# A change to a kernel

A Trainium2 kernel in raw Bass. Each change is traced through the code before it is run; then its result is given, and at the end why.

## The inputs

From the reference program:

~~~python
kernel_name = 'mk_dlrm_tower_d1_rec_r8_d5a166'
~~~

The reference program's inputs, by name, type and shape:

~~~text
dense_ctx: float32 [512, 16]
ids: int32 [512, 40]
tbl_0: float32 [125000, 64]
tbl_1: float32 [1000, 64]
tbl_2: float32 [1000, 64]
tbl_3: float32 [1250, 64]
tbl_4: float32 [1000, 64]
tbl_5: float32 [125000, 64]
tbl_6: float32 [12500, 64]
tbl_7: float32 [12500, 64]
tbl_8: float32 [12500, 64]
tbl_9: float32 [125000, 64]
tbl_10: float32 [12500, 64]
tbl_11: float32 [1000, 64]
tbl_12: float32 [1000, 64]
tbl_13: float32 [12500, 64]
tbl_14: float32 [1250, 64]
tbl_15: float32 [1250, 64]
tbl_16: float32 [1000, 64]
tbl_17: float32 [1000, 64]
tbl_18: float32 [1000, 64]
tbl_19: float32 [1250, 64]
tbl_20: float32 [12500, 64]
tbl_21: float32 [1000, 64]
tbl_22: float32 [1250, 64]
tbl_23: float32 [1250, 64]
tbl_24: float32 [1250, 64]
tbl_25: float32 [1250, 64]
tbl_26: float32 [1250, 64]
tbl_27: float32 [12500, 64]
tbl_28: float32 [1000, 64]
tbl_29: float32 [1250, 64]
tbl_30: float32 [1000, 64]
tbl_31: float32 [1000, 64]
tbl_32: float32 [1000, 64]
tbl_33: float32 [1250, 64]
tbl_34: float32 [1250, 64]
tbl_35: float32 [1250, 64]
tbl_36: float32 [1250, 64]
tbl_37: float32 [1250, 64]
tbl_38: float32 [1250, 64]
tbl_39: float32 [1000, 64]
W_top1: float32 [796, 512]
b_top1: float32 [512]
W_top2: float32 [512, 256]
b_top2: float32 [256]
W_top3: float32 [256, 1]
L0_rec_W: float32 [780, 64, 64]
~~~

## The kernel

This version passes the check below.

~~~python
from contextlib import ExitStack
import numpy as np
import concourse.bass as bass
from concourse import mybir
F32 = mybir.dt.float32
F32R = mybir.dt.float32r
I32 = mybir.dt.int32
ALU = mybir.AluOpType
ACT = mybir.ActivationFunctionType
P = 128
B, F, D = 512, 40, 64
BT = B // P
NPAIR = F // 2
ND = 16
N1, N2 = 512, 256
SEL_ROWS = 32
BANK_TILES = 64
CHUNK_STEPS = 8
SLOTS = 2 * CHUNK_STEPS
RAW, HL, STAT = 3, 2, 3
XB = 3
TR = 125
PICKED = [19, 17, 15]
UNITS = 3
UB, PB = 3, 4
ROW_GROUPS = 8
ROW_SETS = [(12, 14, 16, 18), (8, 9, 10, 11)]
ROW_FIRST_BLOCK = 9
ROW_SPACING = 4
POOL_CHUNKS_EVERY = 1
PLACE_AT_ONCE = 1
ROW_SLACK = 1
POOL_FROM, POOL_TAKES, POOL_EVERY = 66, 1, 2
class Step:
    def __init__(self, k, tiles):
        self.k, self.tiles = k, tiles
        self.group = self.i = self.w = self.pairs = None
        self.on_pool = False
def plan():
    weights, groups, earliest = [], 0, 0
    for k in reversed(range(NPAIR)):
        def pair_step(m):
            return Step(k, [(2 * k + c, (2 * m, 2 * m + 1), ("pair", m)) for c in range(2)])
        ms = [m for m in reversed(range(k + 1, NPAIR)) if k % 2 or m != k + 1]
        sets = [s for s in ROW_SETS if k <= ROW_FIRST_BLOCK and s[0] > k]
        while ms:
            n = len(weights)
            if sets and groups < ROW_GROUPS and n % CHUNK_STEPS <= ROW_SLACK and n >= earliest:
                for i, m in enumerate(sets.pop(0)):
                    ms.remove(m)
                    weights.append(pair_step(m))
                    weights[-1].group, weights[-1].i = groups, i
                for st in weights[n:]:
                    st.pairs = [s.tiles[0][2][1] for s in weights[n:]]
                groups, earliest = groups + 1, n + 4 * ROW_SPACING - 1
            else:
                kept = [m for s in sets for m in s] if groups < ROW_GROUPS else []
                m = next((m for m in ms if m not in kept), ms[0])
                sets = [s for s in sets if m not in s]
                ms.remove(m)
                weights.append(pair_step(m))
        if k % 2:
            weights.append(Step(k, [(2 * k + 1, (2 * k - 1, 2 * k), ("odd", k // 2))]))
        else:
            m = k + 1
            weights.append(Step(k, [(2 * k, (2 * m, 2 * m + 1), ("pair", m)),
                                    (2 * k + 1, (2 * k, 2 * m), ("even", k // 2))]))
    assert groups == ROW_GROUPS
    steps, rows, since = [], [], ROW_SPACING
    for w, st in enumerate(weights):
        st.w = w
        if st.group is not None:
            rows.append(st)
        else:
            steps.append(st)
            since += 1
        if rows and since >= ROW_SPACING:
            steps.append(rows.pop(0))
            since = 1
    steps += rows
    n = 0
    for s, st in enumerate(steps):
        if st.group is None and s >= POOL_FROM and all(kind[0] == "pair" for _, _, kind in st.tiles):
            st.on_pool = n % POOL_EVERY < POOL_TAKES
            n += 1
    return weights, steps
WEIGHTS, STEPS = plan()
NS = len(STEPS)
TILES = [(s, c) for s, st in enumerate(STEPS) if st.group is None for c in range(len(st.tiles))]
NT = len(TILES)
NCHUNK = NS // CHUNK_STEPS
NROWBANK = ROW_GROUPS * 16 // P
NBANK = -(-NT // BANK_TILES)
NZ = NBANK + NROWBANK
LAST = NT - (NBANK - 1) * BANK_TILES
assert NS % CHUNK_STEPS == 0 and ROW_GROUPS * 16 % P == 0 and LAST % 3 == 0
assert NT * 2 + ROW_GROUPS * 16 == F * (F - 1) // 2
def z_index(bank):
    return bank if bank < NBANK - 1 else NZ - 1
def z_place(n):
    bank, i = divmod(n, BANK_TILES)
    q, across = (i % 4, 4) if bank < NBANK - 1 else (i % 3, 3)
    return bank, q, i // across
def z_groups():
    groups, n = [], 0
    while n < NT:
        w = 4 if n // BANK_TILES < NBANK - 1 else 3
        groups.append(list(range(n, n + w)))
        n += w
    return groups
GROUPS = z_groups()
def build(nc, dense_t, ids, ids_t, tables, w_pairs, w1_main, w1_last, w1_dense, b1, w2, b2, w3, out):
    with ExitStack() as ctx:
        def sb(name, shape, dt=F32):
            return ctx.enter_context(nc.sbuf_tensor(name, shape, dt))
        def ps(name, shape):
            return ctx.enter_context(nc.psum_tensor(name, shape, F32))
        def sem(name):
            return ctx.enter_context(nc.semaphore(name))
        idx = sb("idx", [P, BT, F], I32)
        rows = sb("rows", [P, F * BT * D])
        rows_v = rows[:, :].rearrange("p (k q c d) -> p k q c d", k=NPAIR, q=BT, c=2)
        V = sb("V", [P, NPAIR, B])
        VX = sb("VX", [P, 2, B])
        xs = sb("xs", [P, 2, 2, B], F32R)
        X = sb("X", [P, XB, 2, 2, B], F32R)
        wraw = sb("wraw", [P, RAW, SLOTS * D])
        wh = sb("wh", [P, HL, SLOTS * D], F32R)
        wl = sb("wl", [P, HL, SLOTS * D], F32R)
        wst = sb("wst", [P, STAT, SLOTS, 2 * D], F32R)
        prod = sb("prod", [P, PB, 2, B])
        row_prod = sb("row_prod", [P, 2, B])
        zT = sb("zT", [P, NZ, B])
        zb = zT[:, NBANK - 1:NBANK - 1 + NROWBANK].rearrange("p n (q z) -> p n q z", q=BT)
        ident = sb("ident", [P, P])
        sel = sb("sel", [P, 2 * SEL_ROWS - 2])
        b1_sb = sb("b1_sb", [P, N1 // P])
        b2_sb = sb("b2_sb", [P, N2 // P])
        w3_sb = sb("w3_sb", [P, N2 // P])
        y_sb = sb("y_sb", [1, B])
        w1_sb = rows[:, 0:(NZ - 1) * N1].rearrange("p (k n) -> p k n", k=NZ - 1)
        w1_end = sb("w1_end", [P, N1])
        w2_sb = wraw[:, NCHUNK % RAW, :].rearrange("p (k n) -> p k n", k=N1 // P)
        assert (NZ - 1) * N1 <= 6 * 2 * BT * D and N1 // P * N2 == SLOTS * D
        rows_k = rows[:, :].rearrange("p (k n) -> p k n", k=NPAIR)
        pool_prod = [rows_k[:, 17:NPAIR:2, :], rows_k[:, 13:16:2, :], rows_k[:, 6:8, :]]
        POOL_ROWS = 6
        assert not {6, 7, 13} & {m for s in ROW_SETS for m in s} and set(range(15, NPAIR, 2)) == set(PICKED)
        h1 = prod[:, 0:2].rearrange("p a c b -> p (a c) b")
        h2 = prod[:, 2]
        PER = {k: [tables[2 * k + c].shape[0] // TR for c in range(2)] for k in PICKED}
        RMAX = max(max(v) for v in PER.values())
        assert all(tables[2 * k + c].shape[0] == TR * PER[k][c] for k in PICKED for c in range(2))
        tab = rows[:, 0:2 * 2 * RMAX * D].rearrange("p (i c n) -> p i c n", i=2, c=2)
        idb = rows[:, 2 * 2 * RMAX * D:2 * 2 * RMAX * D + 4 * B].bitcast(I32).rearrange("p (i c b) -> p i c b", i=2, c=2)
        picked_under = -(-(4 * RMAX * D + 4 * B) // (2 * BT * D))
        one = zT[:, 0:2 * UNITS, :].rearrange("p (u c) b -> p u c b", c=2)
        row0 = sb("row0", [P, 2 * len(PICKED)])
        U = [ps(f"U{i}", [P, 2, B]) for i in range(UB)]
        zp = ps("zp", [P, B])
        T = ps("T", [P, B])
        ids_in = sem("ids_in")
        small_in = sem("small_in")
        w_mlp_in = sem("w_mlp_in")
        ident0, ident_ready = sem("ident0"), sem("ident_ready")
        sel0, sel_ready = sem("sel0"), sem("sel_ready")
        w1_zeroed = sem("w1_zeroed")
        rows_in = [sem(f"rows_in{k}") for k in range(NPAIR)]
        transposed = sem("transposed")
        v_saved, t_saved = sem("v_saved"), sem("t_saved")
        vx_in = sem("vx_in")
        x_low = sem("x_low")
        x_in = [sem(f"x_in{i}") for i in range(XB)]
        row0_ready = sem("row0_ready")
        table_in = [sem(f"table_in{i}") for i in range(2)]
        one_made, one_used = sem("one_made"), sem("one_used")
        raw_in = [sem(f"raw_in{i}") for i in range(RAW)]
        w_high, w_low, pool_w_low = sem("w_high"), sem("w_low"), sem("pool_w_low")
        w_placed = sem("w_placed")
        u_done = sem("u_done")
        mult_done = sem("mult_done")
        u_copied, pool_done = sem("u_copied"), sem("pool_done")
        row_mult, row_summed = sem("row_mult"), sem("row_summed")
        r_transposed, r_saved = sem("r_transposed"), sem("r_saved")
        z_done = sem("z_done")
        z_saved = sem("z_saved")
        h_done, h_saved = sem("h_done"), sem("h_saved")
        y_done, y_saved, y_out = sem("y_done"), sem("y_saved"), sem("y_out")
        last_step_of = {st.k: s for s, st in enumerate(STEPS)}
        first_step_of = {st.k: s for s, st in reversed(list(enumerate(STEPS)))}
        sum_steps = [s for s, st in enumerate(STEPS) if st.group is None]
        row_steps = [s for s, st in enumerate(STEPS) if st.group is not None]
        pool_steps = [s for s, st in enumerate(STEPS) if st.on_pool]
        dve_steps = [s for s in sum_steps if not STEPS[s].on_pool]
        row_number = {s: i for i, s in enumerate(row_steps)}
        pool_number = {s: i for i, s in enumerate(pool_steps)}
        dve_number = {s: i for i, s in enumerate(dve_steps)}
        last_step_of_chunk = {}
        for s, st in enumerate(STEPS):
            j = st.w // CHUNK_STEPS
            last_step_of_chunk[j] = max(s, last_step_of_chunk.get(j, 0))
        place_after = {max(CHUNK_STEPS * (j - 2) + 2, last_step_of_chunk.get(j - STAT, -1) + 1): j
                       for j in range(2, NCHUNK)}
        R_AT = 8
        order = [("T", NPAIR - 1), ("T", NPAIR - 2)]
        for s, st in enumerate(STEPS):
            if s == first_step_of[st.k]:
                order.append(("B", st.k))
                if st.k >= 2:
                    order.append(("T", st.k - 2))
            order.append(("U", s))
            for bank in range(NROWBANK):
                if s == min(NS - 1, row_steps[len(row_steps) // NROWBANK * (bank + 1) - 1] + R_AT):
                    order.append(("R", bank))
        units_before, made_before, n_units, n_made = {}, {}, 0, 0
        for k in PICKED:
            units_before[k], made_before[k] = n_units, n_made
            n_units += max(PER[k])
            n_made += sum(PER[k])
        step_of_tile = [s for s, _ in TILES]
        last_tile = {}
        for n, (s, c) in enumerate(TILES):
            last_tile[s] = n
        group_of_tile = {n: g for g, tiles in enumerate(GROUPS) for n in tiles}
        last_group_of_bank = {n // BANK_TILES: g for g, tiles in enumerate(GROUPS) for n in tiles}
        Z_LAG, POOL_LAG = 2, 5
        def summed_by(x):
            g = 0
            def due(s):
                if STEPS[s].on_pool:
                    return s + POOL_LAG <= x or pool_number[s] + len(pool_prod) <= sum(n <= x for n in pool_steps)
                return s + Z_LAG <= x or dve_number[s] + PB <= sum(n <= x for n in dve_steps)
            while g < len(GROUPS) and all(due(step_of_tile[n]) for n in GROUPS[g]):
                g += 1
            return g
        def wait_u_read(engine, s):
            if s in row_number:
                engine.wait_ge(row_mult, 2 * (row_number[s] + 1))
            elif s in pool_number:
                engine.wait_ge(u_copied, pool_number[s] + 1)
            else:
                engine.wait_ge(mult_done, dve_number[s] + 1)
        pool_chunks = [j for j in range(POOL_FROM // CHUNK_STEPS + 3, NCHUNK) if j % POOL_CHUNKS_EVERY == 0]
        dve_chunks = [j for j in range(NCHUNK) if j not in pool_chunks]
        def wait_w_low(engine, j):
            if j in pool_chunks:
                engine.wait_ge(pool_w_low, pool_chunks.index(j) + 1)
            else:
                engine.wait_ge(w_low, j + 1 - sum(i <= j for i in pool_chunks))
        def wait_low_placed(engine, j):
            if j >= HL:
                engine.wait_ge(w_placed, 4 * (j - HL + 1))
        def product_buffer(s):
            if s in pool_number:
                return pool_prod[pool_number[s] % len(pool_prod)]
            return prod[:, dve_number[s] % PB]
        def wait_summed(engine, s):
            if s in pool_number:
                n, steps = pool_number[s] - len(pool_prod), pool_steps
            else:
                n, steps = dve_number[s] - PB, dve_steps
            if n >= 0:
                engine.wait_ge(z_done, group_of_tile[last_tile[steps[n]]] + 1)
        def arrival(k):
            return NPAIR - 1 - k
        block = ctx.enter_context(nc.Block())
        @block.gpsimd
        def _(pool):
            def multiply(s):
                i, m = pool_number[s], STEPS[s].tiles[0][2][1]
                pool.wait_ge(u_copied, i + 1)
                pool.tensor_tensor(product_buffer(s), product_buffer(s),
                                   V[:, m:m + 1, :].broadcast_to([P, 2, B]), ALU.mult).then_inc(pool_done, 1)
            def split_low(j):
                pool.wait_ge(w_high, j + 1)
                wait_low_placed(pool, j)
                pool.tensor_tensor(wl[:, j % HL, :], wraw[:, j % RAW, :], wh[:, j % HL, :].bitcast(F32),
                                   ALU.subtract).then_inc(pool_w_low, 1)
            pool.memset(ident[:, :], 0.0).then_inc(ident0, 1)
            pool.wait_ge(ident0, 1)
            pool.affine_select(out=ident[:, :], in_=ident[:, :], compare_op=ALU.not_equal, fill=1.0, base=0,
                               pattern=[[-1, P]], channel_multiplier=1).then_inc(ident_ready, 1)
            for i, (k, c) in enumerate((k, c) for k in PICKED for c in range(2)):
                pool.iota(row0[0:TR, i:i + 1], [[0, 1]], base=0, channel_multiplier=PER[k][c],
                          allow_small_or_imprecise_dtypes=True).then_inc(row0_ready, 1)
            pool.wait_ge(ids_in, 16)
            for k in reversed(range(NPAIR)):
                if k in PICKED:
                    continue
                if k == picked_under - 1:
                    pool.wait_ge(one_used, n_units)
                for f in (2 * k, 2 * k + 1):
                    for q in range(BT):
                        pool.indirect_dma_start(rows_v[:, k, q, f % 2, :], None, tables[f],
                                                bass.IndirectOffsetOnAxis(ap=idx[:, q, f:f + 1], axis=0)
                                                ).then_inc(rows_in[k], 16)
            pool.memset(w1_end[0:96, :], 0.0).then_inc(w1_zeroed, 1)
            for s in range(POOL_FROM, NS):
                if s in pool_number:
                    multiply(s)
                if s % CHUNK_STEPS == 0 and s // CHUNK_STEPS + 2 in pool_chunks:
                    split_low(s // CHUNK_STEPS + 2)
        @block.sync
        def _(sp):
            def load_tables(k):
                i = PICKED.index(k)
                if i >= 2:
                    sp.wait_ge(one_used, units_before[PICKED[i - 1]])
                for c in range(2):
                    sp.dma_start(tab[0:TR, i % 2, c, 0:PER[k][c] * D],
                                 tables[2 * k + c].rearrange("(p r) d -> p (r d)", p=TR)).then_inc(table_in[i % 2], 16)
                sp.dma_start(idb[0:TR, i % 2], ids_t[2 * k:2 * k + 2, :].partition_broadcast(TR)
                             ).then_inc(table_in[i % 2], 16)
            load_tables(PICKED[0])
            sp.dma_start(idx[:, :, :], ids.rearrange("(q p) f -> p q f", p=P)).then_inc(ids_in, 16)
            def load_raw(j):
                if j >= RAW:
                    wait_w_low(sp, j - RAW)
                    sp.wait_ge(w_placed, 4 * (j - RAW + 1))
                sp.dma_start(wraw[:, j % RAW, :], w_pairs[j]).then_inc(raw_in[j % RAW], 16)
            def spread_pair(k):
                a = arrival(k)
                sp.wait_ge(t_saved, a + 1)
                sp.wait_ge(x_low, a + 1)
                if a >= XB:
                    sp.wait_ge(u_done, last_step_of[k + XB] + 1)
                for c in range(2):
                    for half in range(2):
                        sp.dma_start(X[half * D:(half + 1) * D, a % XB, c].bitcast(F32),
                                     xs[c * D:(c + 1) * D, a % 2].bitcast(F32)).then_inc(x_in[a % XB], 16)
            def place_pairs(l):
                sp.wait_ge(v_saved, arrival(2 * l) + 1)
                if 2 * l + 2 < NPAIR:
                    even = next(s for s in dve_steps if STEPS[s].tiles[-1][2] == ("even", l + 1))
                    sp.wait_ge(mult_done, dve_number[even] + 1)
                for i in range(2):
                    sp.dma_start(VX[0:D, i, :], V[i * D:(i + 1) * D, 2 * l, :]).then_inc(vx_in, 16)
                    sp.dma_start(VX[D:P, i, :], V[0:D, 2 * l + 1, :]).then_inc(vx_in, 16)
            for j in range(RAW):
                load_raw(j)
            load_tables(PICKED[1])
            sp.dma_start(b1_sb[:, :], b1).then_inc(small_in, 16)
            sp.dma_start(b2_sb[:, :], b2).then_inc(small_in, 16)
            sp.dma_start(w3_sb[:, :], w3).then_inc(small_in, 16)
            sp.dma_start(zT[96:96 + ND, NZ - 1, :], dense_t).then_inc(small_in, 16)
            load_raw(RAW)
            for what, x in order:
                if what == "T":
                    if x == PICKED[1]:
                        load_tables(PICKED[2])
                    spread_pair(x)
                if what == "B" and x % 2:
                    place_pairs(x // 2)
                if what == "U" and x % CHUNK_STEPS == 0 and x // CHUNK_STEPS + RAW + 1 < NCHUNK:
                    load_raw(x // CHUNK_STEPS + RAW + 1)
            sp.wait_ge(w1_zeroed, 1)
            sp.wait_ge(transposed, NPAIR)
            sp.dma_start(w1_sb, w1_main).then_inc(w_mlp_in, 16)
            for q in range(3):
                n = 2 * LAST // 3
                sp.dma_start(w1_end[32 * q:32 * q + n, :], w1_last[q]).then_inc(w_mlp_in, 16)
            sp.dma_start(w1_end[96:96 + ND, :], w1_dense).then_inc(w_mlp_in, 16)
            wait_w_low(sp, NCHUNK - RAW)
            sp.wait_ge(w_placed, 4 * (NCHUNK - RAW + 1))
            sp.dma_start(w2_sb, w2).then_inc(w_mlp_in, 16)
            sp.wait_ge(y_saved, 1)
            sp.dma_start(out.rearrange("b o -> o b"), y_sb[0:1, :]).then_inc(y_out, 16)
            sp.wait_ge(y_out, 16)
        @block.scalar
        def _(act):
            def split_high(j):
                act.wait_ge(raw_in[j % RAW], 16 * (j // RAW + 1))
                if j >= HL:
                    wait_w_low(act, j - HL)
                nc.scalar.copy(wh[:, j % HL, :], wraw[:, j % RAW, :]).then_inc(w_high, 1)
            def place(j, i):
                q, high = i % 2, i < 2
                if i == 0 and j >= STAT:
                    act.wait_ge(u_done, last_step_of_chunk[j - STAT] + 1)
                if i == 2:
                    wait_w_low(act, j)
                half = q if high else 1 - q
                part = wraw[:, j % RAW, :] if high else wl[:, j % HL, :].bitcast(F32)
                nc.scalar.copy(wst[half * D:(half + 1) * D, j % STAT, :, q * D:(q + 1) * D],
                               part[q * D:(q + 1) * D, :].rearrange("p (t e) -> p t e", e=D)).then_inc(w_placed, 1)
            def copy_u(s):
                act.wait_ge(u_done, s + 1)
                if pool_number[s] == 0:
                    act.wait_ge(transposed, arrival(POOL_ROWS) + 1)
                wait_summed(act, s)
                nc.scalar.copy(product_buffer(s), U[s % UB][:, :, :]).then_inc(u_copied, 1)
            def save_transposes(k):
                a = arrival(k)
                act.wait_ge(transposed, a + 1)
                nc.scalar.copy(V[:, k, :], T[:, :]).then_inc(v_saved, 1)
                if a >= 2:
                    act.wait_ge(x_in[(a - 2) % XB], 64 * ((a - 2) // XB + 1))
                nc.scalar.copy(xs[:, a % 2, 0, :], T[:, :]).then_inc(t_saved, 1)
            def save_z(bank):
                act.wait_ge(z_done, last_group_of_bank[bank] + 1)
                n = P if bank < NBANK - 1 else 96
                nc.scalar.copy(zT[0:n, z_index(bank), :], zp[0:n, :]).then_inc(z_saved, 1)
            for j in range(2):
                split_high(j)
            for j in range(2):
                for i in range(4):
                    place(j, i)
            saved, placing = 0, []
            for what, x in order:
                if what == "T":
                    save_transposes(x)
                elif what == "R":
                    act.wait_ge(r_transposed, x + 1)
                    nc.scalar.copy(zT[:, NBANK - 1 + x, :], T[:, :]).then_inc(r_saved, 1)
                elif what == "U":
                    if x in pool_number:
                        copy_u(x)
                    if x % CHUNK_STEPS == 0 and x // CHUNK_STEPS + 2 < NCHUNK:
                        split_high(x // CHUNK_STEPS + 2)
                    if x in place_after:
                        placing += [(place_after[x], i) for i in range(4)]
                    for _ in range(PLACE_AT_ONCE):
                        if placing:
                            place(*placing.pop(0))
                    while saved < NBANK - 1 and last_group_of_bank[saved] < summed_by(x):
                        save_z(saved)
                        saved += 1
            while saved < NBANK:
                save_z(saved)
                saved += 1
            act.wait_ge(small_in, 64)
            for n in range(N1 // P):
                act.wait_ge(h_done, n + 1)
                nc.scalar.activation(h1[:, n, :], U[n // 2][:, n % 2, :], ACT.Relu,
                                     bias=b1_sb[:, n:n + 1]).then_inc(h_saved, 1)
            for n in range(N2 // P):
                act.wait_ge(h_done, N1 // P + n + 1)
                nc.scalar.activation(h2[:, n, :], U[2][:, n, :], ACT.Relu,
                                     bias=b2_sb[:, n:n + 1]).then_inc(h_saved, 1)
            act.wait_ge(y_done, 1)
            nc.scalar.copy(y_sb[0:1, :], T[0:1, :]).then_inc(y_saved, 1)
        @block.vector
        def _(dve):
            def split_low(j):
                dve.wait_ge(w_high, j + 1)
                wait_low_placed(dve, j)
                nc.vector.tensor_tensor(wl[:, j % HL, :], wraw[:, j % RAW, :], wh[:, j % HL, :].bitcast(F32),
                                        ALU.subtract).then_inc(w_low, 1)
            def split_pair(k):
                a = arrival(k)
                dve.wait_ge(t_saved, a + 1)
                nc.vector.tensor_tensor(xs[:, a % 2, 1, :], V[:, k, :], xs[:, a % 2, 0, :].bitcast(F32),
                                        ALU.subtract).then_inc(x_low, 1)
            def multiply_rows(s):
                st, i = STEPS[s], row_number[s]
                m, dm = st.pairs[0], st.pairs[1] - st.pairs[0]
                dve.wait_ge(u_done, s + 1)
                for q in range(2):
                    if i:
                        dve.wait_ge(row_summed, 2 * i - 1 + q)
                    nc.vector.tensor_tensor(row_prod[:, q, :].rearrange("p (k n) -> p k n", k=4),
                                            U[s % UB][:, q, :].rearrange("p (k n) -> p k n", k=4),
                                            rows_v[:, m:m + 3 * dm + 1:dm, 2 * (st.i % 2) + q].rearrange(
                                                "p k c d -> p k (c d)"), ALU.mult).then_inc(row_mult, 1)
            def sum_rows(s, q):
                st, i = STEPS[s], row_number[s]
                bank, at = divmod(16 * st.group + 8 * (st.i // 2), P)
                dve.wait_ge(row_mult, 2 * i + q + 1)
                nc.vector.tensor_reduce(zb[:, bank, 2 * (st.i % 2) + q, at:at + 8],
                                        row_prod[:, q, :].rearrange("p (n e) -> p n e", e=D),
                                        mybir.AxisListType.X, ALU.add).then_inc(row_summed, 1)
            def multiply(s):
                st = STEPS[s]
                names = [kind for _, _, kind in st.tiles]
                dve.wait_ge(u_done, s + 1)
                wait_summed(dve, s)
                pairs = [m for name, m in names if name == "pair"]
                if pairs:
                    dve.wait_ge(v_saved, arrival(min(pairs)) + 1)
                for name, l in names:
                    if name != "pair":
                        dve.wait_ge(vx_in, 64 * (NPAIR // 2 - l))
                p, u = product_buffer(s), U[s % UB]
                if len(names) == 1:
                    last = nc.vector.tensor_tensor(p[:, 0, :], u[:, 0, :], VX[:, 1, :], ALU.mult)
                elif names[1][0] == "even":
                    nc.vector.tensor_tensor(p[:, 0, :], u[:, 0, :], V[:, names[0][1], :], ALU.mult)
                    last = nc.vector.tensor_tensor(p[:, 1, :], u[:, 1, :], VX[:, 0, :], ALU.mult)
                else:
                    m = names[0][1]
                    last = nc.vector.tensor_tensor(p[:, :, :], u[:, :, :],
                                                   V[:, m:m + 1, :].broadcast_to([P, 2, B]), ALU.mult)
                last.then_inc(mult_done, 1)
            nc.vector.memset(sel[:, :], 0.0).then_inc(sel0, 1)
            dve.wait_ge(sel0, 1)
            for q in range(2):
                nc.vector.memset(sel[q * D:(q + 1) * D, SEL_ROWS - 2 + q:SEL_ROWS - 1 + q], 1.0).then_inc(sel_ready, 1)
            def select(k):
                i = PICKED.index(k)
                dve.wait_ge(table_in[i % 2], 48 * (i // 2 + 1))
                if i == 0:
                    dve.wait_ge(row0_ready, 2 * len(PICKED))
                for t in range(max(PER[k])):
                    unit = units_before[k] + t
                    if unit >= UNITS:
                        dve.wait_ge(one_used, unit - UNITS + 1)
                    for c in range(2):
                        if t < PER[k][c]:
                            nc.vector.tensor_scalar(one[0:TR, unit % UNITS, c, :], idb[0:TR, i % 2, c, :],
                                                    row0[0:TR, 2 * i + c:2 * i + c + 1], float(t),
                                                    ALU.subtract, ALU.is_equal).then_inc(one_made, 1)
            waiting, to_sum = [], []
            for what, x in order:
                if what == "T":
                    if x in PICKED:
                        select(x)
                    if x == PICKED[0]:
                        for j in range(2):
                            split_low(j)
                    waiting.append((x, 1))
                elif what == "U":
                    if x in row_number:
                        multiply_rows(x)
                    elif x in dve_number:
                        multiply(x)
                    if to_sum:
                        sum_rows(*to_sum.pop(0))
                    if x in row_number:
                        to_sum += [(x, q) for q in range(2)]
                    if x % CHUNK_STEPS == 0 and x // CHUNK_STEPS + 2 in dve_chunks:
                        split_low(x // CHUNK_STEPS + 2)
                    waiting = [(k, n - 1) for k, n in waiting]
                due = [k for k, n in waiting if n < 0 or k >= NPAIR - 2
                       or what == "U" and x == last_step_of[STEPS[x].k]]
                for k in due:
                    split_pair(k)
                waiting = [(k, n) for k, n in waiting if k not in due]
            while to_sum:
                sum_rows(*to_sum.pop(0))
        @block.tensor
        def _(pe):
            def transposes(k):
                a = arrival(k)
                if a:
                    pe.wait_ge(t_saved, a)
                if r_before[k]:
                    pe.wait_ge(r_saved, r_before[k])
                if k in PICKED:
                    for t in range(max(PER[k])):
                        unit = units_before[k] + t
                        pe.wait_ge(one_made, made_before[k] + sum(min(t + 1, r) for r in PER[k]))
                        for c in range(2):
                            if t < PER[k][c]:
                                last = nc.tensor.matmul(T[c * D:(c + 1) * D, :],
                                                        tab[0:TR, PICKED.index(k) % 2, c, t * D:(t + 1) * D],
                                                        one[0:TR, unit % UNITS, c, :],
                                                        start=t == 0, stop=t == PER[k][c] - 1)
                        last.then_inc(one_used, 1)
                        if t == max(PER[k]) - 1:
                            pe.wait_ge(one_used, unit + 1)
                            nc.tensor.nop().then_inc(transposed, 1)
                    return
                if a == 1:
                    pe.wait_ge(ident_ready, 1)
                pe.wait_ge(rows_in[k], 2 * BT * 16)
                for q in range(BT):
                    last = nc.tensor.transpose(T[:, q * P:(q + 1) * P],
                                               rows_v[:, k, q, :, :].rearrange("p c d -> p (c d)"), ident[:, :])
                last.then_inc(transposed, 1)
            def products(s):
                st = STEPS[s]
                k, a, chunk = st.k, arrival(st.k), st.w // CHUNK_STEPS
                pe.wait_ge(w_placed, 4 * (chunk + 1))
                if s == first_step_of[k]:
                    pe.wait_ge(x_in[a % XB], 64 * (a // XB + 1))
                if s >= UB:
                    wait_u_read(pe, s - UB)
                if st.group is None:
                    for c, (centre, _, _) in enumerate(st.tiles):
                        slot = 2 * (st.w % CHUNK_STEPS) + c
                        for part in range(2):
                            last = nc.tensor.matmul(U[s % UB][:, c, :], wst[:, chunk % STAT, slot, :],
                                                    X[:, a % XB, centre % 2, part, :], start=part == 0, stop=part == 1)
                else:
                    c = st.i // 2
                    first = 2 * ((st.w - st.i) % CHUNK_STEPS) + c
                    for i in range(2):
                        q = 2 * (st.i % 2) + i
                        for part in range(2):
                            last = nc.tensor.matmul(U[s % UB][:, i, :], X[:, a % XB, c, part, q * P:(q + 1) * P],
                                                    wst[:, chunk % STAT, first:first + 7:2, :],
                                                    start=part == 0, stop=part == 1)
                last.then_inc(u_done, 1)
            def transpose_rows(bank):
                pe.wait_ge(row_summed, 2 * len(row_steps) // NROWBANK * (bank + 1))
                pe.wait_ge(t_saved, t_before[bank])
                if bank:
                    pe.wait_ge(r_saved, bank)
                for q in range(BT):
                    last = nc.tensor.transpose(T[:, q * P:(q + 1) * P], zb[:, bank, q, :], ident[:, :])
                last.then_inc(r_transposed, 1)
            t_before, r_before, n_t, n_r = {}, {}, 0, 0
            for what, x in order:
                if what == "T":
                    r_before[x] = n_r
                    n_t += 1
                elif what == "R":
                    t_before[x] = n_t
                    n_r += 1
            def sums(g):
                tiles = GROUPS[g]
                bank = tiles[0] // BANK_TILES
                of_dve = [dve_number[step_of_tile[n]] for n in tiles if step_of_tile[n] in dve_number]
                of_pool = [pool_number[step_of_tile[n]] for n in tiles if step_of_tile[n] in pool_number]
                if of_dve:
                    pe.wait_ge(mult_done, max(of_dve) + 1)
                if of_pool:
                    pe.wait_ge(pool_done, max(of_pool) + 1)
                if g == 0:
                    pe.wait_ge(sel_ready, 2)
                if tiles[0] % BANK_TILES == 0 and bank:
                    pe.wait_ge(z_saved, bank)
                for n in tiles:
                    _, q, r = z_place(n)
                    s, c = TILES[n]
                    of_quadrant = [m for m in range(bank * BANK_TILES, min(NT, (bank + 1) * BANK_TILES))
                                   if z_place(m)[1] == q]
                    last = nc.tensor.matmul(zp[SEL_ROWS * q:SEL_ROWS * (q + 1), :],
                                            sel[:, SEL_ROWS - 2 - 2 * r:2 * SEL_ROWS - 2 - 2 * r],
                                            product_buffer(s)[:, c, :], start=n == of_quadrant[0],
                                            stop=n == of_quadrant[-1])
                last.then_inc(z_done, 1)
            g = 0
            for what, x in order:
                if what == "T":
                    transposes(x)
                elif what == "U":
                    products(x)
                    while g < summed_by(x):
                        sums(g)
                        g += 1
                elif what == "R":
                    transpose_rows(x)
            while g < len(GROUPS):
                sums(g)
                g += 1
            pe.wait_ge(w_mlp_in, 16 * 6)
            pe.wait_ge(small_in, 64)
            pe.wait_ge(z_saved, NBANK - 1)
            pe.wait_ge(r_saved, NROWBANK)
            for s in range(NS - UB, NS):
                wait_u_read(pe, s)
            for n in range(N1 // P):
                for b in range(NZ - 1):
                    nc.tensor.matmul(U[n // 2][:, n % 2, :], w1_sb[:, b, n * P:(n + 1) * P], zT[:, b, :],
                                     start=b == 0, stop=False)
            pe.wait_ge(z_saved, NBANK)
            for n in range(N1 // P):
                nc.tensor.matmul(U[n // 2][:, n % 2, :], w1_end[0:96 + ND, n * P:(n + 1) * P],
                                 zT[0:96 + ND, NZ - 1, :], start=False, stop=True).then_inc(h_done, 1)
            for n in range(N2 // P):
                for b in range(N1 // P):
                    if n == 0:
                        pe.wait_ge(h_saved, b + 1)
                    last = nc.tensor.matmul(U[2][:, n, :], w2_sb[:, b, n * P:(n + 1) * P], h1[:, b, :],
                                            start=b == 0, stop=b == N1 // P - 1)
                last.then_inc(h_done, 1)
            pe.wait_ge(t_saved, NPAIR)
            for b in range(N2 // P):
                pe.wait_ge(h_saved, N1 // P + b + 1)
                last = nc.tensor.matmul(T[0:1, :], w3_sb[:, b:b + 1], h2[:, b, :], start=b == 0,
                                        stop=b == N2 // P - 1)
            last.then_inc(y_done, 1)
def laid_out(inputs):
    W = np.asarray(inputs["L0_rec_W"])
    number = {pair: n for n, pair in enumerate(zip(*np.triu_indices(F, k=1)))}
    zeros = np.zeros((D, D), W.dtype)
    w = [[[zeros, zeros] for _ in range(SLOTS)] for _ in range(NCHUNK)]
    product = {}
    for st in WEIGHTS:
        for c, (centre, partners, _) in enumerate(st.tiles):
            for q, j in enumerate(partners):
                p = number[(min(centre, j), max(centre, j))]
                w[st.w // CHUNK_STEPS][2 * (st.w % CHUNK_STEPS) + c][q] = W[p] if centre < j else W[p].T
                product[st.w, c, q] = p
    w_pairs = np.array(w).transpose(0, 2, 3, 1, 4).reshape(NCHUNK, P, SLOTS * D)
    W1 = np.asarray(inputs["W_top1"])
    main = np.zeros((NZ - 1, P), np.int64)
    last = np.zeros((3, 2 * LAST // 3), np.int64)
    for n, (s, c) in enumerate(TILES):
        bank, q, r = z_place(n)
        for half in range(2):
            if bank < NBANK - 1:
                main[bank, SEL_ROWS * q + 2 * r + half] = product[STEPS[s].w, c, half]
            else:
                last[q, 2 * r + half] = product[STEPS[s].w, c, half]
    for st in WEIGHTS:
        if st.group is not None:
            for c in range(2):
                for half in range(2):
                    bank, at = divmod(16 * st.group + 8 * c + 2 * st.i + half, P)
                    main[NBANK - 1 + bank, at] = product[st.w, c, half]
    W2 = np.asarray(inputs["W_top2"])
    return {
        "dense_t": np.asarray(inputs["dense_ctx"]).T,
        "ids": np.asarray(inputs["ids"]),
        "ids_t": np.asarray(inputs["ids"]).T,
        **{f"tbl_{f}": np.asarray(inputs[f"tbl_{f}"]) for f in range(F)},
        "w_pairs": w_pairs,
        "w1_main": W1[main].transpose(1, 0, 2),
        "w1_last": W1[last],
        "w1_dense": W1[F * (F - 1) // 2:],
        "b1": np.asarray(inputs["b_top1"]).reshape(N1 // P, P).T,
        "w2": W2.reshape(N1 // P, P, N2).transpose(1, 0, 2),
        "b2": np.asarray(inputs["b_top2"]).reshape(N2 // P, P).T,
        "w3": np.asarray(inputs["W_top3"]).reshape(N2 // P, P).T,
    }
def kernel(**inputs):
    import concourse.bacc as bacc
    from concourse.bass_utils import run_bass_kernel_spmd
    nc = bacc.Bacc("TRN2", target_bir_lowering=False, num_devices=1)
    arrays, aps = {}, {}
    for name, a in laid_out(inputs).items():
        a = np.ascontiguousarray(a)
        arrays[f"in_{name}"] = a
        aps[name] = nc.dram_tensor(f"in_{name}", a.shape, mybir.dt.from_np(a.dtype), kind="ExternalInput").ap()
    out = nc.dram_tensor("out_y", (B, 1), F32, kind="ExternalOutput").ap()
    tables = [aps.pop(f"tbl_{f}") for f in range(F)]
    build(nc, tables=tables, out=out, **aps)
    r = run_bass_kernel_spmd(nc, [arrays], core_ids=[0])
    return r.results[0]["out_y"]
~~~

## The check

Each version is built for the chip and then run in the instruction-level simulator with its race detector on. The run must end, and the outputs must be finite and agree with the reference within bounds. A version can fail by a data race, a semaphore race, a deadlock, NaN or inf, wrong values, a read of memory that it has not written, or a refusal by the build. The simulator fills memory that was never written with NaN and refuses most reads of bytes that still belong to an earlier tile.

## Change 1, to the kernel above

~~~diff
--- before.py
+++ after.py
@@ -26,8 +26,7 @@
 ROW_GROUPS = 8
 ROW_SETS = [(12, 14, 16, 18), (8, 9, 10, 11)]
 ROW_FIRST_BLOCK = 9
-ROW_SPACING = 4
-POOL_CHUNKS_EVERY = 1
+ROW_SPACING = 3
 PLACE_AT_ONCE = 1
 ROW_SLACK = 1
 POOL_FROM, POOL_TAKES, POOL_EVERY = 66, 1, 2
@@ -240,7 +239,7 @@
                 engine.wait_ge(u_copied, pool_number[s] + 1)
             else:
                 engine.wait_ge(mult_done, dve_number[s] + 1)
-        pool_chunks = [j for j in range(POOL_FROM // CHUNK_STEPS + 3, NCHUNK) if j % POOL_CHUNKS_EVERY == 0]
+        pool_chunks = range(POOL_FROM // CHUNK_STEPS + 3, NCHUNK)
         dve_chunks = [j for j in range(NCHUNK) if j not in pool_chunks]
         def wait_w_low(engine, j):
             if j in pool_chunks:
~~~

### Trace

1. Hunk 1: `ROW_SPACING` 4 → 3, and `POOL_CHUNKS_EVERY` is deleted. This touches `earliest`, the interleaving in `steps`, and derived numbers, among them `last_step_of_chunk`, `place_after`, the R position, `row_prod`, U slots and `row_summed`. Hunk 2: `pool_chunks` becomes a range. It touches `w_low` and `pool_w_low` counts.

2. Hunk 2. `j % 1 == 0` was always true, so the values remain 11..24. `in`, `.index(j)` and `sum(i <= j ...)` all work on a range. No other line names the deleted constant.

3. Does the weight order change, or `assert groups == ROW_GROUPS` fail? Blocks 19..0 have 1,1,3,3,...,19,19 steps, so NS=200 and NCHUNK=25. A group needs n%8 ≤ 1. After n=56, `earliest` is 67 instead of 71, and residues 3..7 in between admit nothing. By hand: block 9 starts at 50, uses six others, and groups at 56. Block 8 (61..71) finds only 64 and 65, below 67. Then 72, 88, 104, 120 (the set 8..11), 136, 152 and 168 follow. That is eight groups, same as with 4. NT=326, LAST=6, NROWBANK=1, NZ=7; 652+128=780 closes the assert.

4. Positions. Row 0 is at 56; w60,61 at 57,58; row at 59; w62,63 at 60,61; row at 62; w64,65 at 63,64; row at 65; w66 at 66. Each group sits at n, n+3, n+6, n+9 and then realigns. The last is 168,171,174,177, so `steps += rows` adds nothing back to back.

5. Can `row_prod` deadlock the Vector queue? `multiply_rows` waits `row_summed` for `2 * i - 1 + q`. After the row at 56, `to_sum` gains two entries, popped at 57 and 58. At 59, i=1 needs 1 then 2, both already issued. At 177, i=31 needs 61 and 62, issued at 175 and 176. Spacing 3 is exactly enough, with pops running on Pool steps too.

6. U has three slots, so rows 56, 59, 62 and 65 share slot 2. `products(59)` calls `wait_u_read(pe, 56)`, which is `row_mult` ≥ 2, covering both halves; at 65 it is 6. The PSUM reuse is ordered.

7. Does `place_after` lose a key? For j=n/8+3 the key is max(8j-14, n+9+1)=n+10, both terms equal: 66 for j=10, 178 for j=24. Other keys are 8j-14, so all are distinct and eight apart. Placement i=0 at x=66 waits `u_done` ≥ 66, reached by step 65. Part i=2 of j=12 runs at 84 and needs its low split from x=80; Pool reaches that after copies up to 80. Chunk 8 is first used at 63 and was placed at 50..53.

8. Could X be overwritten under a delayed row? Block 9 ends at 65, while block 8 begins at 58 and issues `T` 6. `spread_pair(6)` waits `u_done` for `last_step_of[9] + 1` = 66. X for 6 is needed only at 85. Likewise `T` 2 at 112 waits 114, `T` 1 at 127 waits 130, `T` 0 at 144 waits 146. `save_transposes` waits, besides `transposed`, only for the pair two arrivals back.

9. Pool buffers. The first Pool step is 66; its copy waits `transposed` ≥ 14, and `T` 6 was issued at 58. Buffers use rows 17,19,13,15,6,7; row steps read 12,14,16,18 and 8..11, disjoint.

10. Can the sums stall? `copy_u` number p waits for Pool p-3's group. Its four tiles reach at most Pool p-2, due because (p-2)+3 ≤ p+1. `multiply` number d waits for d-4; neighbours d-3 and the intervening Pool step are due by count. Normal steps keep their order, and rows only lengthen distances. A bank change waits `z_saved`, issued by Scalar at the same x, behind placements needing only earlier steps.

11. R moves to 177+8=185. `row_summed` ≥ 64 arrives from sums at 178 and 179. `t_before` is 20, since `T` 0 is at 144, and Scalar overwrites `zb` only after `r_transposed`. `place_pairs` still follows the even multiply: w127 at 125, B 3 at 127.

12. `laid_out` indexes by `st.w` and `TILES`; weights and tile order are unchanged, so W1 rows match. SBUF and operand shapes are unchanged.

13. No fault was found. The riskiest access is the reuse of `row_prod` three steps later, closed by the pops at x+1 and x+2 together with `dve.wait_ge(row_summed, 2 * i - 1 + q)`. The forecast is a pass.

Verdict before the run: it passes the check (chance of passing: 95 in 100).

### Result

The version passed the check.

## Why change 1 passed

A near version deadlocked:

~~~text
DeadlockException: Deadlock detected!
simulate(): machine quiescent with 22 timeline(s) still parked — deadlock:
  core 0 I-1011: parked on SemWait { wait: SyncWait { sync_type: semaphore, id: 148, ant_name: Some("u_done"), wait_mode: sem_ge_imm, wait_value: Some(57), wait_reg: None }, receive_overhead_ns: 8 }
  core 0 I-1662: parked on SemWait { wait: SyncWait { sync_type: semaphore, id: 153, ant_name: Some("row_summed"), wait_mode: sem_ge_imm, wait_value: Some(2), wait_reg: None }, receive_overhead_ns: 7 }
[cut]
~~~

From that version to this one:

~~~diff
--- before.py
+++ after.py
@@ -24,11 +24,10 @@
 UNITS = 3
 UB, PB = 3, 4
-ROW_GROUPS = 16
+ROW_GROUPS = 8
 ROW_SETS = [(12, 14, 16, 18), (8, 9, 10, 11)]
 ROW_FIRST_BLOCK = 9
-ROW_SPACING = 2
-POOL_CHUNKS_EVERY = 1
+ROW_SPACING = 3
 PLACE_AT_ONCE = 1
-ROW_SLACK = 4
+ROW_SLACK = 1
 POOL_FROM, POOL_TAKES, POOL_EVERY = 66, 1, 2
 class Step:
@@ -241,5 +240,5 @@
             else:
                 engine.wait_ge(mult_done, dve_number[s] + 1)
-        pool_chunks = [j for j in range(POOL_FROM // CHUNK_STEPS + 3, NCHUNK) if j % POOL_CHUNKS_EVERY == 0]
+        pool_chunks = range(POOL_FROM // CHUNK_STEPS + 3, NCHUNK)
         dve_chunks = [j for j in range(NCHUNK) if j not in pool_chunks]
         def wait_w_low(engine, j):
~~~

The tightest point is the single `row_prod` buffer. The Vector queue runs in order, and `multiply_rows` must meet `dve.wait_ge(row_summed, 2 * i - 1 + q)`. The sums that raise the semaphore are issued later in that same queue, one per step, by `if to_sum: sum_rows(*to_sum.pop(0))`, which stands after the multiply. A row step's two sums therefore come at x+1 and x+2. With `ROW_SPACING = 3` the rows at 56 and 59 have sums at 57 and 58 between them, so the waits for 1 and 2 can be met. The last pair, 174 and 177, has sums at 175 and 176 before waits for 61 and 62.

In the near version `ROW_SLACK = 4` lets a group start at weight 50, and `ROW_SPACING = 2` puts its rows at 50 and 52. Only half 0 is summed at 51. Half 1 of step 52 waits for `row_summed` ≥ 2, but that sum is issued only after `multiply_rows(52)` returns. This is the message's wait value 2. TensorE then stops before step 55, which needs that row read. The wait for `u_done` 57 is likely Scalar's placement of chunk 9, since chunk 6's last step is 56. The rule comes from the code's queue order, and the message agrees.

On a chip. No chip run of this version is shown, and a pass in the simulator leaves that open.

The trace in hindsight. The forecast was right. Step 5 decided it: it asked whether the Vector queue blocks itself, and found spacing 3 "exactly enough", which the spacing 2 run bears out. Recounting gives the groups at 56, 72, 88, 104, 120, 136, 152 and 168, the rows at 56, 59, 62 and 65, the placement keys 66 to 178, the `u_done` waits 66, 114, 130 and 146, and R at 185. The pass settles for the simulator the doubts on delayed rows in step 8, Pool and sum progress in step 10, and the moved transpose in step 11. No step rested on left-out lines.

To carry over. When steps that share one buffer are moved closer together, count how many of the releasing instructions the same in-order queue issues between two uses. Here two sums at one per step need a spacing of at least 3.
